# A change to a kernel

A Trainium2 kernel in Tile. Each change is traced through the code before it is run; then its result is given, and at the end why.

## The inputs

The reference program's inputs, by name, type and shape:

~~~text
L0_attn_a_batch: float32 [2, 2048, 256]
L0_attn_a_W_qkv: float32 [256, 768]
L0_attn_a_u_qkv: float32 [768]
L0_attn_a_sigma_qkv: float32 [1]
L0_attn_a_W_proj: float32 [256, 256]
L0_attn_a_u_proj: float32 [256]
L0_attn_a_sigma_proj: float32 [1]
L0_attn_b_W1: float32 [256, 256]
L0_attn_b_b1: float32 [256]
L0_attn_b_W2: float32 [16, 256]
L0_attn_b_b2: float32 [16]
L0_attn_b_W3: float32 [16, 256]
L0_attn_b_b3: float32 [16]
L0_attn_b_A: float32 [256, 16]
L0_ffn_gate_w: float32 [8, 256]
L0_ffn_gate_b: float32 [8]
L0_ffn_w1: float32 [8, 256, 256]
L0_ffn_b1: float32 [8, 256]
L0_ffn_w3: float32 [8, 256, 256]
L0_ffn_b3: float32 [8, 256]
L0_ffn_w2: float32 [8, 256, 256]
L0_ffn_b2: float32 [8, 256]
L0_ffn_ws1: float32 [512, 256]
L0_ffn_bs1: float32 [512]
L0_ffn_ws3: float32 [512, 256]
L0_ffn_bs3: float32 [512]
L0_ffn_ws2: float32 [256, 512]
L0_ffn_bs2: float32 [256]
~~~

## The kernel

This version passes the check below. Parts that the changes do not touch are left out, as marked.

~~~python
from contextlib import ExitStack
import concourse.bass as bass
import concourse.tile as tile
from concourse import mybir
from concourse._compat import with_exitstack
from concourse.masks import make_identity
F32 = mybir.dt.float32
BF16 = mybir.dt.bfloat16
I32 = mybir.dt.int32
AF = mybir.ActivationFunctionType
ALU = mybir.AluOpType
AX = mybir.AxisListType
PSUM = bass.MemoryType.PSUM
P = 128
D = 256
B = 2
N = 2048
H = 16
HD = 16
NG = 4
CH = 512
NB = CH // P
NCH = N // CH
TC = B * NCH
E = 8
TOPK = 2
SH = 512
NS = 16
NZ = D + 2 * NS
EPS = 1e-5
MASKED = -1e30
BLK = N // P
EB = (TOPK * N + E * (P - 1)) // P
WE = 3 * 2 * D
BE = 3 * D
XTS = 3
XNS = 4
FW = 8
WORDS = -(-EB // FW)
QTS = 6
KTS = NG * (NCH + 1)
LOW = -3e38
LAG = 3
@with_exitstack
def hybrid_block(
# ... lines 46 to 67 left out
):
    nc = tc.nc
    const = ctx.enter_context(tc.tile_pool(name="const", bufs=1))
    small = ctx.enter_context(tc.tile_pool(name="small", bufs=3))
    X = []
    for c in range(TC):
        t = const.tile([P, NB, D], F32, tag=f"x{c}", name=f"x{c}")
        X.append(t)
    def load_x(c):
        return X[c], x[c * CH:(c + 1) * CH, :].rearrange("(n p) d -> p n d", p=P)
    for c in range(2):
        nc.sync.dma_start(*load_x(c))
    ident = const.tile([P, P], F32, tag="ident", name="ident")
    make_identity(nc, ident)
    nhalf = const.tile([P, NB], F32, tag="nhalf", name="nhalf")
    nc.gpsimd.memset(nhalf, -0.5)
    def stat_steps(xc, nm, halves=False):
        st = small.tile([P, NB, 6], F32, tag="lnst", name=f"lnst_{nm}")
        mv = small.tile([P, NB, 2], F32, tag="lnmv", name=f"lnmv_{nm}")
        ve = small.tile([P, NB], F32, tag="lnve", name=f"lnve_{nm}")
        rs = small.tile([P, NB], F32, tag="lnrs", name=f"lnrs_{nm}")
        for i in range(NB):
            nc.vector.bn_stats(st[:, i, :], xc[:, i, :])
            nc.vector.bn_aggr(mv[:, i, :], st[:, i, :])
            if i == 1 and halves:
                yield 1
        nc.vector.tensor_scalar_add(ve, mv[:, :, 1], EPS)
        nc.gpsimd.tensor_tensor(rs, ve, nhalf, ALU.pow)
        yield 1
        return mv, rs
    def norm_steps(xc, xn, nm, stats=None, eng=None):
        mv, rs = stats or (yield from stat_steps(xc, nm))
        for i in range(NB):
            (eng or nc.vector).tensor_scalar(
                xn[:, i, :], xc[:, i, :], mv[:, i, 0:1], rs[:, i:i + 1], ALU.subtract, ALU.mult
            )
        yield 1
    def flip_steps(xn, xT, bank, nm):
        for d in range(2):
            ps = bank(f"flip_{nm}_{d}")
            for i in range(NB):
                nc.tensor.transpose(
                    ps[:, i * P:(i + 1) * P], xn[:, i, d * P:(d + 1) * P], ident
                )
            nc.scalar.copy(xT[:, d, :], ps)
            yield 1
    XS = [tc.dram_tile([EB * P, D], F32, name=f"xs{b}") for b in range(B)]
    YS = [tc.dram_tile([EB * P, D], F32, name=f"ys{b}") for b in range(B)]
    with tc.tile_pool(name="aw", bufs=1) as aw, ExitStack() as aw_ctx:
        maskq = aw.tile([P, CH], F32, tag="maskq", name="maskq")
        nc.gpsimd.memset(maskq, 0.0)
        nc.gpsimd.affine_select(
            out=maskq[:, CH - P:], in_=maskq[:, CH - P:], pattern=[[-1, P]],
            compare_op=ALU.is_ge, fill=MASKED, base=0, channel_multiplier=1,
        )
        junk = aw.tile([P, CH], BF16, tag="junk", name="junk")
        zeros = aw.tile([P, D], F32, tag="zeros", name="zeros")
        nc.gpsimd.memset(zeros, 0.0)
        later = [load_x(c) for c in range(2, TC)]
        later += [
            (t.rearrange("(p r) d -> p r d", p=P)[:, r, :], zeros) for t in XS for r in range(EB)
        ]
        heads = ident.rearrange("p (j r) -> p j r", r=32)
        kbias = aw.tile([P, 1], F32, tag="kbias", name="kbias")
        nc.vector.reduce_sum(kbias, heads[:, :, HD], axis=AX.X)
        qsel = aw.tile([P, 1], F32, tag="qsel", name="qsel")
        nc.vector.reduce_sum(qsel, heads[:, :, 0:HD], axis=AX.XY)
        nc.vector.tensor_scalar(qsel, qsel, HD ** -0.5, None, ALU.mult)
        nmax = []
        for i in range(2):
            t = aw.tile([P, NB, 32], F32, tag=f"nmax{i}", name=f"nmax{i}")
            nc.gpsimd.memset(t, 0.0)
            nmax.append(t)
        KT = []
        for i in range(KTS):
            t = aw.tile([P, CH], F32, tag=f"kT{i}", name=f"kT{i}")
            KT.append(t)
        V = []
        for c in range(NCH):
            t = aw.tile([P, NB, H, 32], F32, tag=f"v{c}", name=f"v{c}")
            V.append(t)
        ptp = aw_ctx.enter_context(tc.tile_pool(name="ptp", bufs=6))
        def wide(nm):
            return ptp.tile([P, 2, CH], F32, tag="pt", name=nm).rearrange("p a n -> p (a n)")
        def load_w(w_d, u_d, s_d, cols, nm):
            w = aw.tile([P, 2, cols], F32, tag=f"w_{nm}", name=f"w_{nm}")
            nc.scalar.dma_start(w, w_d.rearrange("(c p) n -> p c n", p=P))
            if cols > D:
                u = wide(f"u_{nm}")[:, 0:cols]
            else:
                u = aw.tile([P, cols], F32, tag="u", name=f"u_{nm}")
            nc.scalar.dma_start(u, u_d.partition_broadcast(P))
            sp = aw.tile([P, 1], F32, tag=f"sp_{nm}", name=f"sp_{nm}")
            nc.scalar.dma_start(sp, s_d.rearrange("a b -> (a b)").partition_broadcast(P))
            return w, u, sp
        loaded = load_w(wqkv, uqkv, sqkv, 3 * D, "qkv")
        w_qkv = loaded[0]
        ones = aw.tile([P, P], F32, tag="ones", name="ones")
        nc.gpsimd.memset(ones, 1.0)
        def spectral(w, u, sp, cols, nm, bank):
            n = cols // P
            v = aw.tile([P, 2], F32, tag=f"v_{nm}", name=f"v_{nm}")
            for c in range(2):
                nc.vector.tensor_tensor_reduce(
                    wide(f"t_{nm}_{c}")[:, 0:cols], w[:, c, :], u, 1.0, 0.0, ALU.mult, ALU.add, v[:, c:c + 1]
                )
            ps = bank(f"psr_{nm}")
            for m in range(n):
                for c in range(2):
                    nc.tensor.matmul(
                        ps[:, m:m + 1], w[:, c, m * P:(m + 1) * P], v[:, c:c + 1],
                        start=c == 0, stop=c == 1,
                    )
            r = aw.tile([P, n], F32, tag=f"r_{nm}", name=f"r_{nm}")
            nc.vector.tensor_copy(r, ps[:, 0:n])
            s = aw.tile([P, 2], F32, tag=f"s_{nm}", name=f"s_{nm}")
            nc.vector.tensor_mul(v, v, v)
            nc.vector.tensor_mul(r, r, r)
            nc.vector.reduce_sum(s[:, 0:1], v, axis=AX.X)
            nc.vector.reduce_sum(s[:, 1:2], r, axis=AX.X)
            ps = bank(f"pss_{nm}")
            nc.tensor.matmul(ps[:, 0:2], ones, s, start=True, stop=True)
            f = aw.tile([P, 1], F32, tag=f"f_{nm}", name=f"f_{nm}")
            ru = aw.tile([P, 1], F32, tag=f"ru_{nm}", name=f"ru_{nm}")
            nc.vector.reciprocal(f, ps[:, 0:1])
            nc.vector.tensor_mul(f, f, ps[:, 1:2])
            nc.gpsimd.tensor_tensor(ru, f, nhalf[:, 0:1], ALU.pow)
            nc.vector.tensor_mul(f, f, ru)
            nc.vector.reciprocal(f, f)
            nc.vector.tensor_mul(f, f, sp)
            return f
        with ExitStack() as ac:
            xnp = ac.enter_context(tc.tile_pool(name="xnp", bufs=1))
            xtp = ac.enter_context(tc.tile_pool(name="xtp", bufs=3))
            skp = ac.enter_context(tc.tile_pool(name="skp", bufs=2))
            qtp = ac.enter_context(tc.tile_pool(name="qtp", bufs=QTS))
            oap = ac.enter_context(tc.tile_pool(name="oap", bufs=2))
            otp = ac.enter_context(tc.tile_pool(name="otp", bufs=2))
            okp = ac.enter_context(tc.tile_pool(name="okp", bufs=1))
            ps_st = ac.enter_context(tc.tile_pool(name="ps_st", bufs=2, space=PSUM))
            ps_m = ac.enter_context(tc.tile_pool(name="ps_m", bufs=4, space=PSUM))
            xnT, kT, qT, otok = {}, {}, {}, {}
            factors, nk, stats = {}, [0], {}
            order = [[0, 1, 2, 3], [1, 2, 3, 0]]
            LAST = (1, 0)
            def bank(nm):
                return ps_m.tile([P, CH], F32, tag="mm", name=nm)
            def prepare(b, c, g):
                if g == 0:
                    xn = xnp.tile([P, NB, D], F32, tag="xn", name=f"xna_{b}_{c}")
                    yield from norm_steps(
                        X[b * NCH + c], xn, f"a{b}_{c}", stats.pop((b, c)), nc.gpsimd
                    )
                    t = xnT[b, c] = xtp.tile([P, 2, CH], F32, tag="xnT", name=f"xnTa_{b}_{c}")
                    yield from flip_steps(xn, t, bank, f"a{b}_{c}")
                ps = bank(f"psk_{b}_{g}_{c}")
                for d in range(2):
                    nc.tensor.matmul(
                        ps, w_qkv[:, d, g * P:(g + 1) * P], xnT[b, c][:, d, :],
                        start=d == 0, stop=d == 1,
                    )
                held = (b, c) == LAST
                qT[b, g, c] = qtp.tile(
                    [P, CH], F32, tag=f"qT{g}" if held else "qT", name=f"qT_{b}_{g}_{c}",
                    bufs=1 if held else QTS,
                )
                nc.scalar.activation(qT[b, g, c], ps, AF.Identity, scale=factors["q"])
                sk = skp.tile([P, CH], F32, tag="sk", name=f"sk_{b}_{g}_{c}")
                nc.scalar.activation(sk, ps, AF.Identity, scale=factors["k"])
                t = kT[b, g, c] = KT[nk[0] % KTS]
                if nk[0] < KTS:
                    nc.gpsimd.tensor_copy(t, kbias.to_broadcast([P, CH]))
                nk[0] += 1
                for j in range(4):
                    o = 32 * j + HD
                    nc.sync.dma_start(t[o - HD:o, :], sk[o:o + HD, :])
                yield
            def make_v(b, c, i):
                ps = bank(f"psv_{b}_{c}_{i}")
                for k in range(2):
                    for d in range(2):
# ... lines 249 to 253 left out
                nc.vector.tensor_scalar(
                    V[c][:, i:i + 2].rearrange("p n h r -> p (n h) r")[:, :, 0:HD],
                    ps.rearrange("p (n d) -> p n d", d=HD), factors["k"], None, ALU.mult,
                )
            class Maxima:
                def __init__(self, b, c, g):
                    self.unit, self.q = (b, c, g), qT[b, g, c]
                    self.part = small.tile(
                        [P, NB, 4, NCH], F32, tag="part", name=f"part_{b}_{g}_{c}"
                    )
                    self.full = [(kc, i) for kc in range(c) for i in range(NB)] + [(c, NB - 1)]
                    self.diag = [(c, i) for i in reversed(range(NB - 1))]
                    self.left = len(self.full) + len(self.diag)
                def pick(self, n):
                    self.left -= 1
                    for k, (_, i) in enumerate(self.diag):
                        if (i + 1) * P == n:
                            return self.diag.pop(k)
                    return self.full.pop(0) if self.full else self.diag.pop(0)
                def step(self, kc, i, j0):
                    b, c, g = self.unit
                    last = kc == c
                    n = (i + 1) * P if last else CH
                    pair = []
                    for j in range(j0, j0 + 2):
                        r = slice(32 * j, 32 * j + 32)
                        ps = bank(f"psm_{b}_{g}_{c}_{i}_{kc}_{j}")
                        nc.tensor.matmul(
                            ps[:, :n], self.q[r, i * P:(i + 1) * P], kT[b, g, kc][r, :n],
                            start=True, stop=True,
                        )
                        pair.append((j, ps))
                    for j, ps in pair:
                        m = self.part[:, i, j, kc:kc + 1]
                        if last:
# ... lines 289 to 291 left out
                            )
                        else:
                            nc.vector.reduce_max(m, ps[:, :n], axis=AX.X)
            def shift(b, c, g, part, t):
                nc.vector.tensor_reduce(
                    t[:, :, 0:4], part[:, :, :, 0:c + 1], AX.X, ALU.max, negate=True
                )
                tt = small.tile([P, NB * 32], F32, tag="nmt", name=f"nmt_{b}_{g}_{c}", bufs=2)
                nc.vector.transpose(tt, t.rearrange("p n r -> p (n r)"))
                rows = qT[b, g, c][HD::32, :].rearrange("j (n a t) -> j n a t", a=4, t=32)
                for a in range(4):
                    nc.sync.dma_start(
                        rows[:, :, a, :],
                        tt[32 * a:32 * a + 4, :].rearrange("j (n t) -> j n t", t=32),
                    )
            acc = {}
            def softmaxes(b, c, g):
                q = qT[b, g, c]
                for n, kb in enumerate([*range(NB * c, NB * (c + 1)), *range(NB * c)]):
                    diag = kb >= NB * c
                    off = (kb - NB * c) * P if diag else 0
                    ks = slice((kb % NB) * P, (kb % NB + 1) * P)
                    k = kT[b, g, kb // NB]
                    pts = []
                    for h in range(2):
                        st = ps_st.tile([P, 2, CH], F32, tag="st", name=f"st_{b}_{g}_{c}_{kb}_{h}")
                        for i in range(2):
                            r = slice(32 * (2 * h + i), 32 * (2 * h + i) + 32)
                            nc.tensor.matmul(
                                st[:, i, off:], k[r, ks], q[r, off:], start=True, stop=True
                            )
                        pt = ptp.tile([P, 2, CH], F32, tag="pt", name=f"pt_{b}_{g}_{c}_{kb}_{h}")
# ... lines 324 to 332 left out
            def values(b, c, g, n, kb, off, pts):
                o = bank(f"o_{b}_{g}_{c}_{kb}")
                for j in range(4):
                    nc.tensor.matmul(
                        o[32 * j:32 * j + 32, off:], V[kb // NB][:, kb % NB, 4 * g + j, :],
                        pts[j // 2][:, j % 2, off:], start=True, stop=True,
                    )
                if n == 0:
                    acc[b, c, g] = oap.tile([P, CH], F32, tag="oa", name=f"oa_{b}_{g}_{c}")
                    nc.scalar.copy(acc[b, c, g], o)
                else:
                    t = oap.tile([P, CH], F32, tag="op", name=f"op_{b}_{g}_{c}_{kb}", bufs=2)
# ... lines 345 to 347 left out
            def finish(b, c, g):
                ot = acc.pop((b, c, g))
                ps = bank(f"pso_{b}_{g}_{c}")
                for i in range(NB):
                    nc.tensor.transpose(ps[:, i * P:(i + 1) * P], ot[:, i * P:(i + 1) * P], ident)
                pv = ps.rearrange("p (m r) -> p m r", r=32)
                rc = small.tile([P, NB * 4], F32, tag="rc", name=f"rc_{b}_{g}_{c}")
                nc.vector.reciprocal(rc, pv[:, :, HD])
                if g == 0:
                    otok[b, c] = okp.tile([P, NB, NG, 4 * HD], F32, tag="otok", name=f"otok_{b}_{c}")
                nc.vector.tensor_tensor(
                    otok[b, c][:, :, g, :].rearrange("p n (j d) -> p n j d", d=HD),
                    pv[:, :, 0:HD].rearrange("p (n j) d -> p n j d", j=4),
                    rc.rearrange("p (n j) -> p n j", j=4).unsqueeze(3).to_broadcast([P, NB, 4, HD]),
                    ALU.mult,
                )
            def project(b, c, i, box):
                if i not in box:
                    tk = otok[b, c].rearrange("p n g e -> p n (g e)")
                    ps = bank(f"psf_{b}_{c}_{i}")
                    for k in range(2):
                        for d in range(2):
# ... lines 370 to 373 left out
                    box[i] = otp.tile([P, CH], F32, tag="oT", name=f"oT_{b}_{c}_{i}")
                    nc.scalar.copy(box[i], ps)
                    return
                pj = bank(f"psj_{b}_{c}_{i}")
                for k in range(2):
                    for d in range(2):
# ... lines 380 to 383 left out
                        )
                xs = X[b * NCH + c][:, i:i + 2, :].rearrange("p n d -> p (n d)")
                nc.vector.scalar_tensor_tensor(xs, pj, factors["p"], xs, ALU.mult, ALU.add)
            units = [(b, c, g) for b in range(B) for c in order[b] for g in range(NG)]
            def preparations(n):
                todo = [units[n + 1]] if n + 1 < len(units) else []
                todo = [u for u in todo if u[:2] != LAST]
                if units[n][:2] == (0, NCH - 1):
                    todo.append((*LAST, units[n][2]))
                return (
                    (s for u in todo for s in prepare(*u)),
                    sum(4 if u[2] == 0 else 1 for u in todo),
                )
            ahead = {}
            for n in range(len(units)):
                for u in ([units[n + 1]] if n + 1 < len(units) else []) + [
                    (*LAST, units[n][2])
                ] * (units[n][:2] == (0, NCH - 1)):
                    if u[2] == 0 and (u[:2] != LAST or n < NG * NCH):
                        ahead[n - 2] = u[:2]
            def statistics(b, c):
                stats[b, c] = yield from stat_steps(X[b * NCH + c], f"a{b}_{c}", True)
            def make_vs(b, c):
                todo = [(b, c, 0), (b, c, 2)] if (b, c) != LAST else []
                if b == LAST[0] and c == order[b][0]:
                    todo += [(*LAST, 0), (*LAST, 2)]
                for k, v in enumerate(todo):
                    after(k + 1, make_v, *v)
            tick = [0]
            due = []
            def after(k, fn, *args):
                due.append((tick[0] + k, fn, args))
            def proceed():
                tick[0] += 1
                now = [d for d in due if d[0] <= tick[0]]
                due[:] = [d for d in due if d[0] > tick[0]]
                for _, fn, args in now:
                    fn(*args)
            def count(c):
                return NB * (c + 1)
            ready, mx, sm, behind = {}, None, None, None
            nm, na = 0, 0
            ac.enter_context(tc.manual_schedule())
            for _ in statistics(*units[0][:2]):
                pass
            first = prepare(*units[0])
            for _ in range(3):
                next(first)
            f = factors["k"] = spectral(*loaded, 3 * D, "qkv", bank)
            factors["q"] = aw.tile([P, 1], F32, tag="fq", name="fq")
            nc.vector.tensor_mul(factors["q"], f, qsel)
            for _ in first:
                pass
            for t in V:
                nc.gpsimd.memset(t, 1.0)
            loaded = load_w(wproj, uproj, sproj, D, "proj")
            w_proj = loaded[0]
            coming, steps, stat = iter(()), 0, iter(())
            while na < len(units) or due or behind:
                cols, n_m = CH, CH
                run_a = na < len(units) and ready.get(na, tick[0] + 1) <= tick[0]
                run_m = nm < len(units) and nm - na < QTS - 1
                if run_a:
                    u = units[na]
                    if sm is None:
                        sm = softmaxes(*u)
                        left_a = count(u[1])
                        if u[2] == 0 and u[0] == 1:
                            make_vs(u[0], u[1])
                    done = count(u[1]) - left_a
                    cols = CH - done * P if done < NB else CH
                if run_m:
                    w = units[nm]
                    if mx is None:
                        for _ in coming:
                            pass
                        for _ in stat:
                            pass
                        mx = Maxima(*w)
                        coming, steps = preparations(nm)
                        if nm in ahead:
                            stat = statistics(*ahead[nm])
                        if w[2] == 0 and w[0] == 0:
                            after(mx.left - 1, make_v, w[0], w[1], 0)
                            after(mx.left, make_v, w[0], w[1], 2)
                    kc, i = mx.pick(cols)
                    n_m = (i + 1) * P if kc == w[1] else CH
                for h in range(2):
                    if run_a:
                        got = next(sm)
                    if run_m:
                        mx.step(kc, i, 2 - 2 * h)
                if behind:
                    values(*behind)
                    behind = None
                if run_a:
                    behind = (*u, *got)
                    left_a -= 1
                    if not left_a:
                        sm, na = None, na + 1
                        after(4, finish, *u)
                        if u[2] == NG - 1:
                            box = {}
                            for k, i in enumerate((0, 2, 0, 2)):
                                after(5 + k, project, u[0], u[1], i, box)
                if run_m:
                    small_set = n_m <= 256 or not run_a
                    if steps and (small_set or steps == 4 or mx.left <= steps + 1):
                        next(coming, None)
                        steps -= 1
                    elif small_set:
                        next(stat, None)
                    if nm == 1 and not mx.left:
                        factors["p"] = spectral(*loaded, D, "proj", bank)
                    if later:
                        nc.sync.dma_start(*later.pop(0))
                    if not mx.left:
                        shift(*w, mx.part, nmax[nm % 2])
                        ready[nm] = tick[0] + LAG
                        mx, nm = None, nm + 1
                proceed()
    fw = ctx.enter_context(tc.tile_pool(name="fw", bufs=1))
    cw = ctx.enter_context(tc.tile_pool(name="cw", bufs=1))
    ew = ctx.enter_context(tc.tile_pool(name="ew", bufs=3))
    rw = ctx.enter_context(tc.tile_pool(name="rw", bufs=2))
    ps_ab = ctx.enter_context(tc.tile_pool(name="ps_ab", bufs=4, space=PSUM))
    ps_y = ctx.enter_context(tc.tile_pool(name="ps_y", bufs=2, space=PSUM))
    ps_x = ctx.enter_context(tc.tile_pool(name="ps_x", bufs=2, space=PSUM))
    ctx.enter_context(tc.manual_schedule())
    def weight(src, shape, nm, eng):
        t = fw.tile(shape, F32, tag=nm, name=nm)
        eng.dma_start(t, src)
        return t
    def row(src, n, nm, eng):
        t = fw.tile([P, n], F32, tag=nm, name=nm)
        eng.dma_start(t, src.partition_broadcast(P))
        return t
    gw_s = weight(gw, [P, 2, E], "gw", nc.sync)
    gb_s = row(gb, E, "gb", nc.sync)
    ws1_s = weight(ws1, [P, 2, SH], "ws1", nc.sync)
    ws3_s = weight(ws3, [P, 2, SH], "ws3", nc.sync)
    bs1_s = weight(bs1, [P, 4], "bs1", nc.sync)
    bs3_s = weight(bs3, [P, 4], "bs3", nc.sync)
    bs2_s = row(bs2, D, "bs2", nc.sync)
    ws2_s = weight(ws2, [P, 4, D], "ws2", nc.sync)
    we_s = fw.tile([P, E * WE], F32, tag="we", name="we")
    for e in range(E):
        nc.sync.dma_start(we_s[:, e * WE:(e + 1) * WE], we[:, e, :])
    be_s = row(be, E * BE, "be", nc.sync)
    wz_s = weight(wz, [P, 2, NZ], "wz", nc.sync)
    bz_s = row(bz, NZ, "bz", nc.sync)
    before = fw.tile([P, E, E], F32, tag="before", name="before")
    nc.gpsimd.memset(before, 1.0)
# ... lines 537 to 540 left out
    tri = fw.tile([P, P], BF16, tag="tri", name="tri")
# ... lines 542 to 546 left out
    one = fw.tile([P, P], BF16, tag="one", name="one")
    nc.gpsimd.memset(one, 1.0)
    level = fw.tile([P, TOPK, E], F32, tag="level", name="level")
# ... lines 550 to 552 left out
    zero = fw.tile([P, E * BLK], BF16, tag="zero", name="zero")
    nc.gpsimd.memset(zero, 0.0)
    fill = fw.tile([P, E, BLK], F32, tag="fill", name="fill")
    for k in range(BLK):
        nc.gpsimd.memset(fill[:, :, k:k + 1], float(P * k))
    slot_j = fw.tile([1, WORDS * FW, E], F32, tag="slot_j", name="slot_j")
    for j in range(WORDS * FW):
        nc.gpsimd.memset(slot_j[:, j, :], float(j))
    place = fw.tile([1, WORDS, FW], F32, tag="place", name="place")
    for j in range(FW):
        nc.gpsimd.memset(place[:, :, j:j + 1], float(8 ** j))
    between = fw.tile([1, 1], F32, tag="between", name="between")
    def side_bank(nm):
        return ps_x.tile([P, CH], F32, tag="px", name=nm)
    scores, picks, sel, slots, gates, words = {}, {}, {}, {}, {}, {}
    xhat, xhatT = {}, {}
    live, held = [0], [0]
    added, mixed, sorted_, placed, joined, ran = set(), set(), set(), set(), set(), set()
    def feature_major(nm):
        while live[0] >= XTS:
            yield None
        live[0] += 1
        return cw.tile([P, 2, CH], F32, tag="xT", name=f"xT_{nm}", bufs=XTS)
    def token_major(nm):
        while held[0] >= XNS:
            yield None
        held[0] += 1
        return cw.tile([P, NB, D], F32, tag="xn", name=f"xn_{nm}", bufs=XNS)
    def normed(xc, xn, nm):
        st = small.tile([P, NB, 6], F32, tag="lnst", name=f"lnst_{nm}")
        mv = small.tile([P, NB, 2], F32, tag="lnmv", name=f"lnmv_{nm}")
        ve = small.tile([P, NB], F32, tag="lnve", name=f"lnve_{nm}")
        rs = small.tile([P, NB], F32, tag="lnrs", name=f"lnrs_{nm}")
# ... lines 586 to 594 left out
        for h in range(2):
            yield (0.75, 0, 0, 0)
            for i in range(2 * h, 2 * h + 2):
                nc.vector.tensor_scalar(
                    xn[:, i, :], xc[:, i, :], mv[:, i, 0:1], rs[:, i:i + 1],
                    ALU.subtract, ALU.mult,
                )
    def flipped(xn, xT, nm):
        yield (0, 1.2, 0.9, 0)
        for d in range(2):
            ps = side_bank(f"flip_{nm}_{d}")
            for i in range(NB):
                nc.tensor.transpose(
                    ps[:, i * P:(i + 1) * P], xn[:, i, d * P:(d + 1) * P], ident
                )
            nc.scalar.copy(xT[:, d, :], ps)
    def route(f, c):
        b, q = divmod(c, NCH)
        nm = f"{f}_{c}"
        while f == 1 and c not in mixed:
            yield None
        if q == 0:
            scores[f, b] = rw.tile([P, BLK, E], F32, tag="lg", name=f"lg_{f}_{b}", bufs=1)
            picks[f, b] = rw.tile([P, TOPK, BLK, E], F32, tag="pick", name=f"pick_{f}_{b}", bufs=1)
            sel[f, b] = rw.tile([P, E, BLK], BF16, tag="sel", name=f"sel_{f}_{b}", bufs=1)
        blk = slice(q * NB, (q + 1) * NB)
        xn = yield from token_major(f"f{nm}")
        yield from normed(X[c], xn, f"f{nm}")
        xhat[f, c] = xn
        yield (0, 0, 0, 2.4)
        nc.gpsimd.tensor_tensor(
            X[c], X[c], bs2_s.unsqueeze(1).to_broadcast([P, NB, D]), ALU.add
        )
        xT = yield from feature_major(f"f{nm}")
        yield from flipped(xn, xT, f"f{nm}")
        xhatT[f, c] = xT
        yield (0.2, 0, 1.8, 0)
# ... lines 632 to 639 left out
        nc.vector.tensor_tensor(
            lg, ps[:, :NB * E].rearrange("p (n e) -> p n e", e=E),
            gb_s.unsqueeze(1).to_broadcast([P, NB, E]), ALU.add,
        )
        yield (1.6, 0, 0, 0)
        ge = small.tile([P, NB, E, E], F32, tag="ge", name=f"ge_{nm}", bufs=2)
        nc.vector.tensor_tensor(
            ge, lg.unsqueeze(2).to_broadcast([P, NB, E, E]),
            lg.unsqueeze(3).to_broadcast([P, NB, E, E]), ALU.is_ge,
        )
        nc.vector.tensor_tensor(
            ge, ge, before.unsqueeze(1).to_broadcast([P, NB, E, E]), ALU.mult
        )
        up = small.tile([P, NB, E], F32, tag="rup", name=f"rup_{nm}", bufs=2)
        dn = small.tile([P, NB, E], F32, tag="rdn", name=f"rdn_{nm}", bufs=2)
# ... lines 655 to 659 left out
        for k in range(TOPK):
            nc.vector.tensor_tensor(
                pk[:, k, blk, :], up, level[:, k, :].unsqueeze(1).to_broadcast([P, NB, E]),
                ALU.is_equal,
            )
# ... lines 665 to 668 left out
    def sort(f, b):
        nm = f"{f}_{b}"
        s = sel[f, b].rearrange("p e n -> p (e n)")
        yield (0.8, 0, 0, 0)
        run = rw.tile([P, E * BLK], BF16, tag="run", name=f"run_{nm}", bufs=1)
# ... lines 674 to 677 left out
        n = E * BLK
        nc.tensor.matmul(ps[:, 0:n], tri, s, start=True, stop=False)
        nc.tensor.matmul(ps[:, 0:n], one, run, start=False, stop=True)
        nc.tensor.matmul(
            ps[:, n:n + E], one, run.rearrange("p (e n) -> p e n", e=E)[:, :, 0],
            start=True, stop=True,
        )
        u = rw.tile([P, E + 1], F32, tag="u", name=f"u_{nm}", bufs=1)
# ... lines 686 to 688 left out
        cnt = rw.tile([P, E], F32, tag="cnt", name=f"cnt_{nm}", bufs=1)
        nc.vector.tensor_tensor(cnt, u[:, 1:], u[:, 0:E], ALU.subtract)
        over = rw.tile([P, E, BLK], F32, tag="over", name=f"over_{nm}", bufs=1)
        nc.vector.tensor_tensor(
            over, cnt.unsqueeze(2).to_broadcast([P, E, BLK]), fill, ALU.is_gt
        )
        nbl = rw.tile([P, E], F32, tag="nbl", name=f"nbl_{nm}", bufs=1)
        nc.vector.reduce_sum(nbl, over, axis=AX.X)
        ex = rw.tile([P, E, E], F32, tag="ex", name=f"ex_{nm}", bufs=1)
        nc.vector.tensor_tensor(ex, before, nbl.unsqueeze(1).to_broadcast([P, E, E]), ALU.mult)
        yield (0.7, 0, 0, 0)
        base = rw.tile([P, E], F32, tag="base", name=f"base_{nm}", bufs=1)
        nc.vector.reduce_sum(base, ex, axis=AX.X)
        sh = rw.tile([P, E], F32, tag="sh", name=f"sh_{nm}", bufs=1)
        nc.vector.scalar_tensor_tensor(sh, base, float(P), u[:, 0:E], ALU.mult, ALU.subtract)
        pos = rw.tile([P, E, BLK], F32, tag="pos", name=f"pos_{nm}", bufs=1)
        nc.vector.tensor_tensor(
            pos, ps[:, 0:n].rearrange("p (e n) -> p e n", e=E),
            sh.unsqueeze(2).to_broadcast([P, E, BLK]), ALU.add,
        )
        yield (1.2, 0, 0, 0)
        at = rw.tile([P, TOPK, BLK], F32, tag="at", name=f"at_{nm}", bufs=1)
        pr = rw.tile([P, BLK, E], F32, tag="pr", name=f"pr_{nm}", bufs=1)
        slots[f, b] = rw.tile([P, TOPK, BLK], I32, tag="slot", name=f"slot_{nm}")
# ... lines 713 to 721 left out
        past = rw.tile([1, WORDS * FW, E], F32, tag="past", name=f"past_{nm}", bufs=1)
        nc.vector.tensor_tensor(
            past, slot_j, base[0:1].unsqueeze(1).to_broadcast([1, WORDS * FW, E]), ALU.is_ge
        )
        who = rw.tile([1, WORDS, FW], F32, tag="who", name=f"who_{nm}", bufs=1)
# ... lines 727 to 729 left out
        wf = rw.tile([1, WORDS], F32, tag="wf", name=f"wf_{nm}", bufs=1)
        nc.vector.reduce_sum(wf, who, axis=AX.X)
        words[f, b] = rw.tile([1, WORDS], I32, tag="words", name=f"words_{nm}")
        nc.vector.tensor_copy(words[f, b], wf)
    def weigh(f, b):
        nm = f"{f}_{b}"
        lg = scores[f, b]
        yield (0.6, 0.4, 0, 0)
        m = rw.tile([P, BLK], F32, tag="m", name=f"m_{nm}", bufs=1)
        nc.vector.reduce_max(m, lg, axis=AX.X)
        nc.vector.tensor_tensor(lg, lg, m.unsqueeze(2).to_broadcast([P, BLK, E]), ALU.subtract)
        nc.scalar.activation(lg, lg, AF.Exp)
        yield (1.5, 0, 0, 0)
        nc.vector.reduce_sum(m, lg, axis=AX.X)
        nc.vector.reciprocal(m, m)
        g = gates[f, b] = rw.tile([P, TOPK, BLK], F32, tag="gate", name=f"gate_{nm}")
        pr = rw.tile([P, BLK, E], F32, tag="prg", name=f"prg_{nm}", bufs=1)
        for k in range(TOPK):
            nc.vector.tensor_tensor(pr, picks[f, b][:, k], lg, ALU.mult)
            nc.vector.reduce_sum(g[:, k, :], pr, axis=AX.X)
        nc.vector.tensor_tensor(g, g, m.unsqueeze(1).to_broadcast([P, TOPK, BLK]), ALU.mult)
    def scatter(f, b):
        while (f, b) not in sorted_:
            yield None
        for c in range(NCH):
            for i in range(NB):
                for k in range(TOPK):
                    yield (0, 0, 0, 1.3)
                    n = c * NB + i
                    ins = nc.gpsimd.indirect_dma_start(
                        out=XS[b], out_offset=bass.IndirectOffsetOnAxis(
                            ap=slots[f, b][:, k, n:n + 1], axis=0
                        ),
                        in_=xhat[f, b * NCH + c][:, i, :], in_offset=None,
                    )
                    tc.declare_no_dep(ins.ins, group=f"sc{f}_{b}", reason="the slots differ")
# ... lines 766 to 771 left out
    def combine(f, c):
        b, q = divmod(c, NCH)
        while (f, b) not in ran:
            yield None
        got = {}
        for i in range(NB + 1):
            if i < NB:
                n = q * NB + i
                for k in range(TOPK):
                    yield (0, 0, 0, 1.3)
                    y = ew.tile([P, D], F32, tag="yg", name=f"yg_{f}_{c}_{i}_{k}", bufs=4)
                    nc.gpsimd.indirect_dma_start(
                        out=y, out_offset=None, in_=YS[b],
                        in_offset=bass.IndirectOffsetOnAxis(
                            ap=slots[f, b][:, k, n:n + 1], axis=0
                        ),
                    )
                    got[i, k] = y
            elif q == NCH - 1:
                yield (0, 0, 0, 1.5)
            if i > 0:
                yield (1.0, 0, 0, 0)
                n = q * NB + i - 1
                for k in range(TOPK):
                    nc.vector.scalar_tensor_tensor(
                        X[c][:, i - 1, :], got.pop((i - 1, k)), gates[f, b][:, k, n:n + 1],
                        X[c][:, i - 1, :], ALU.mult, ALU.add,
                    )
        if f == 0:
            joined.add(c)
            return
        while (f, c) not in added:
            yield None
        nc.sync.dma_start(
            out[c * CH:(c + 1) * CH, :].rearrange("(n p) d -> p n d", p=P), X[c]
        )
    def mixer(c):
# ... lines 809 to 811 left out
        xn = yield from token_major(f"b{c}")
# ... lines 813 to 815 left out
        z = cw.tile([P, NB, NZ], F32, tag="z", name=f"z_{c}")
# ... lines 817 to 828 left out
        t = cw.tile([P, NB, D], F32, tag="spt", name=f"spt_{c}")
        u = cw.tile([P, NB, D], F32, tag="spu", name=f"spu_{c}")
# ... lines 831 to 835 left out
        bcm = small.tile([P, NB, NS], F32, tag="bcm", name=f"bcm_{c}", bufs=2)
        bc = small.tile([P, NB], F32, tag="bc", name=f"bc_{c}", bufs=2)
# ... lines 838 to 857 left out
    def shared(f, c):
        nm = f"{f}_{c}"
        xT = xhatT.pop((f, c))
        h = []
        for i in range(4):
            cs = slice(i * P, (i + 1) * P)
            t = cw.tile([P, CH], F32, tag="hsh", name=f"hsh_{nm}_{i}", bufs=4)
            for w, side in ((ws1_s, 0), (ws3_s, 1)):
                ps = ps_ab.tile([P, CH], F32, tag="ab", name=f"s{side}_{nm}_{i}")
# ... lines 867 to 879 left out
        for n in range(NB // 2):
            ps = ps_y.tile([P, 2, D], F32, tag="py", name=f"sy_{nm}_{n}")
# ... lines 882 to 894 left out
    def routed(f, b):
        xs, turned, h, reg = {}, {}, {}, {}
        nm = f"{f}_{b}"
# ... lines 898 to 907 left out
        def expert(j, eng):
            return (ws[eng][j // FW] >> (3 * (j % FW))) & (E - 1)
        def load(j):
            if j < EB and j not in xs:
                xs[j] = ew.tile([P, D], F32, tag="xs", name=f"xs_{nm}_{j}", bufs=4)
                nc.sync.dma_start(xs[j], XS[b][j * P:(j + 1) * P, :])
        def turn(i):
# ... lines 915 to 917 left out
            ps = ps_ab.tile([P, 2, D], F32, tag="ab", name=f"tr_{nm}_{i}")
# ... lines 919 to 923 left out
            turned[i] = ew.tile([P, 2, D], F32, tag="turned", name=f"turned_{nm}_{i}", bufs=3)
            a, z = halves[0][1], halves[-1][1] + 1
            nc.scalar.copy(turned[i][:, a:z, :], ps[:, a:z, :])
        def up(j):
# ... lines 928 to 931 left out
            ps = ps_ab.tile([P, CH], F32, tag="ab", name=f"eu_{nm}_{j}")
# ... lines 933 to 938 left out
            a = ew.tile([P, CH], F32, tag="ea", name=f"ea_{nm}_{j}", bufs=2)
            nc.vector.tensor_add(a, ps, be_s[:, bass.ds(o, CH)])
            t = ew.tile([P, D], F32, tag="es", name=f"es_{nm}_{j}", bufs=3)
            nc.scalar.activation(t, a[:, 0:D], AF.Silu)
            h[j] = (t, a)
        def gate(j):
            if j < EB:
                t, a = h[j]
                nc.vector.tensor_tensor(t, t, a[:, D:], ALU.mult)
                h[j] = t
        def down(j):
# ... lines 950 to 953 left out
            ps = ps_y.tile([P, CH], F32, tag="py", name=f"ed_{nm}_{j}")
# ... lines 955 to 961 left out
            y = ew.tile([P, D], F32, tag="ey", name=f"ey_{nm}_{j}", bufs=2)
# ... lines 963 to 988 left out
    def chunks(b):
        return range(b * NCH, (b + 1) * NCH)
    def routing():
        for f, b in rows:
            for c in chunks(b):
                yield from route(f, c)
            yield from sort(f, b)
            yield from weigh(f, b)
    def moving():
        yield from scatter(0, 0)
        yield from scatter(0, 1)
        for f, b in rows[:2]:
            for c in chunks(b):
                yield from combine(f, c)
            yield from scatter(1, b)
        for c in range(TC):
            yield from combine(1, c)
    def mixing():
        for c in range(TC):
            yield from mixer(c)
    free = [0.0] * 4
    LEAD = (1.7, 1.3, 0.0, 2.7)
    AHEAD = (1.5, 1.5, 0.2, 2.7)
# ... lines 1012 to 1042 left out
    todo = list(rows)
# ... lines 1044 to 1046 left out
    while sides or todo or shares or mains:
        if "share" not in mains:
            fit = [s for s in shares if s in xhatT]
            wait = "experts" in mains or (todo and todo[0] in placed)
            if fit and (live[0] >= XTS or not wait):
                shares.remove(fit[0])
                mains["share"] = shared(*fit[0])
# ... lines 1054 to 1074 left out
    def rows(w):
        return w.reshape(w.shape[0] // P, P, w.shape[1]).transpose(1, 0, 2)
    def per_expert(w):
        wt = w.transpose(0, 2, 1)
        return wt.reshape(E, wt.shape[1] // P, P, wt.shape[2]).transpose(2, 0, 1, 3)
    w1, w3, w2 = (per_expert(a[f"ffn_{k}"]) for k in ("w1", "w3", "w2"))
    def joined(w):
        q, k, v = (w[..., i * D:(i + 1) * D] for i in range(3))
        qk = np.stack([t.reshape(*t.shape[:-1], H, HD) for t in (q, k)], axis=-2)
        return np.concatenate([qk.reshape(*w.shape[:-1], 2 * D), v], axis=-1)
# ... lines 1085 to 1107 left out
def kernel(**inputs):
# ... lines 1109 to 1113 left out
    for name, a in _laid_out(inputs).items():
        a = np.ascontiguousarray(a)
        arrays[f"in_{name}_dram"] = a
        args.append(
            nc.dram_tensor(
# ... lines 1119 to 1121 left out
    args.append(nc.dram_tensor("out_0_dram", (B * N, D), F32, kind="ExternalOutput").ap())
# ... lines 1123 to 1127 left out
~~~

## The check

Each version is built for the chip and then run in the instruction-level simulator with its race detector on. The run must end, and the outputs must be finite and agree with the reference within bounds. A version can fail by a data race, a semaphore race, a deadlock, NaN or inf, wrong values, a read of memory that it has not written, or a refusal by the build. The simulator fills memory that was never written with NaN and refuses most reads of bytes that still belong to an earlier tile. Tile gives a tile its slot at its first write; tiles of one tag take their slots in the order in which the code first writes them, while other ready work may be reordered; a deadlock over slots is found when the kernel is built.

## Change 1, to the kernel above

~~~diff
--- before.py
+++ after.py
@@ -39,6 +39,8 @@
 WORDS = -(-EB // FW)
 QTS = 6
 KTS = NG * (NCH + 1)
+KTE = 8
+EARLY = 8
 LOW = -3e38
 LAG = 3
 @with_exitstack
@@ -75,8 +77,9 @@
         X.append(t)
     def load_x(c):
         return X[c], x[c * CH:(c + 1) * CH, :].rearrange("(n p) d -> p n d", p=P)
-    for c in range(2):
-        nc.sync.dma_start(*load_x(c))
+    for h in range(2):
+        t, src = load_x(0)
+        nc.sync.dma_start(t[:, 2 * h:2 * h + 2, :], src[:, 2 * h:2 * h + 2, :])
     ident = const.tile([P, P], F32, tag="ident", name="ident")
     make_identity(nc, ident)
     nhalf = const.tile([P, NB], F32, tag="nhalf", name="nhalf")
@@ -114,6 +117,7 @@
     XS = [tc.dram_tile([EB * P, D], F32, name=f"xs{b}") for b in range(B)]
     YS = [tc.dram_tile([EB * P, D], F32, name=f"ys{b}") for b in range(B)]
     with tc.tile_pool(name="aw", bufs=1) as aw, ExitStack() as aw_ctx:
+        aw_ctx.enter_context(tc.manual_schedule())
         maskq = aw.tile([P, CH], F32, tag="maskq", name="maskq")
         nc.gpsimd.memset(maskq, 0.0)
         nc.gpsimd.affine_select(
@@ -141,6 +145,8 @@
         KT = []
         for i in range(KTS):
             t = aw.tile([P, CH], F32, tag=f"kT{i}", name=f"kT{i}")
+            if i < KTE:
+                nc.gpsimd.tensor_copy(t, kbias.to_broadcast([P, CH]))
             KT.append(t)
         V = []
         for c in range(NCH):
@@ -161,16 +167,18 @@
             nc.scalar.dma_start(sp, s_d.rearrange("a b -> (a b)").partition_broadcast(P))
             return w, u, sp
         loaded = load_w(wqkv, uqkv, sqkv, 3 * D, "qkv")
+        nc.scalar.dma_start(*load_x(1))
         w_qkv = loaded[0]
         ones = aw.tile([P, P], F32, tag="ones", name="ones")
         nc.gpsimd.memset(ones, 1.0)
-        def spectral(w, u, sp, cols, nm, bank):
+        def spectral(w, u, sp, cols, nm, bank, got):
             n = cols // P
             v = aw.tile([P, 2], F32, tag=f"v_{nm}", name=f"v_{nm}")
             for c in range(2):
                 nc.vector.tensor_tensor_reduce(
                     wide(f"t_{nm}_{c}")[:, 0:cols], w[:, c, :], u, 1.0, 0.0, ALU.mult, ALU.add, v[:, c:c + 1]
                 )
+            yield 1
             ps = bank(f"psr_{nm}")
             for m in range(n):
                 for c in range(2):
@@ -185,6 +193,7 @@
             nc.vector.tensor_mul(r, r, r)
             nc.vector.reduce_sum(s[:, 0:1], v, axis=AX.X)
             nc.vector.reduce_sum(s[:, 1:2], r, axis=AX.X)
+            yield 1
             ps = bank(f"pss_{nm}")
             nc.tensor.matmul(ps[:, 0:2], ones, s, start=True, stop=True)
             f = aw.tile([P, 1], F32, tag=f"f_{nm}", name=f"f_{nm}")
@@ -195,7 +204,8 @@
             nc.vector.tensor_mul(f, f, ru)
             nc.vector.reciprocal(f, f)
             nc.vector.tensor_mul(f, f, sp)
-            return f
+            got(f)
+            yield 1
         with ExitStack() as ac:
             xnp = ac.enter_context(tc.tile_pool(name="xnp", bufs=1))
             xtp = ac.enter_context(tc.tile_pool(name="xtp", bufs=3))
@@ -207,17 +217,14 @@
             ps_st = ac.enter_context(tc.tile_pool(name="ps_st", bufs=2, space=PSUM))
             ps_m = ac.enter_context(tc.tile_pool(name="ps_m", bufs=4, space=PSUM))
             xnT, kT, qT, otok = {}, {}, {}, {}
-            factors, nk, stats = {}, [0], {}
+            factors, nk, normed = {}, [0], {}
             order = [[0, 1, 2, 3], [1, 2, 3, 0]]
             LAST = (1, 0)
             def bank(nm):
                 return ps_m.tile([P, CH], F32, tag="mm", name=nm)
             def prepare(b, c, g):
                 if g == 0:
-                    xn = xnp.tile([P, NB, D], F32, tag="xn", name=f"xna_{b}_{c}")
-                    yield from norm_steps(
-                        X[b * NCH + c], xn, f"a{b}_{c}", stats.pop((b, c)), nc.gpsimd
-                    )
+                    xn = normed.pop((b, c))
                     t = xnT[b, c] = xtp.tile([P, 2, CH], F32, tag="xnT", name=f"xnTa_{b}_{c}")
                     yield from flip_steps(xn, t, bank, f"a{b}_{c}")
                 ps = bank(f"psk_{b}_{g}_{c}")
@@ -235,7 +242,7 @@
                 sk = skp.tile([P, CH], F32, tag="sk", name=f"sk_{b}_{g}_{c}")
                 nc.scalar.activation(sk, ps, AF.Identity, scale=factors["k"])
                 t = kT[b, g, c] = KT[nk[0] % KTS]
-                if nk[0] < KTS:
+                if KTE <= nk[0] < KTS:
                     nc.gpsimd.tensor_copy(t, kbias.to_broadcast([P, CH]))
                 nk[0] += 1
                 for j in range(4):
@@ -385,24 +392,32 @@
                 xs = X[b * NCH + c][:, i:i + 2, :].rearrange("p n d -> p (n d)")
                 nc.vector.scalar_tensor_tensor(xs, pj, factors["p"], xs, ALU.mult, ALU.add)
             units = [(b, c, g) for b in range(B) for c in order[b] for g in range(NG)]
+            def coming_to(n):
+                if n == EARLY:
+                    return []
+                k = n + 1 + (n < EARLY)
+                return units[k:k + 1]
             def preparations(n):
-                todo = [units[n + 1]] if n + 1 < len(units) else []
-                todo = [u for u in todo if u[:2] != LAST]
+                todo = [u for u in coming_to(n) if u[:2] != LAST]
                 if units[n][:2] == (0, NCH - 1):
                     todo.append((*LAST, units[n][2]))
                 return (
                     (s for u in todo for s in prepare(*u)),
-                    sum(4 if u[2] == 0 else 1 for u in todo),
+                    sum(3 if u[2] == 0 else 1 for u in todo),
                 )
             ahead = {}
             for n in range(len(units)):
-                for u in ([units[n + 1]] if n + 1 < len(units) else []) + [
-                    (*LAST, units[n][2])
-                ] * (units[n][:2] == (0, NCH - 1)):
+                for u in coming_to(n) + [(*LAST, units[n][2])] * (units[n][:2] == (0, NCH - 1)):
                     if u[2] == 0 and (u[:2] != LAST or n < NG * NCH):
-                        ahead[n - 2] = u[:2]
+                        ahead[n - 2 + (u[:2] == LAST)] = u[:2]
             def statistics(b, c):
-                stats[b, c] = yield from stat_steps(X[b * NCH + c], f"a{b}_{c}", True)
+                s = yield from stat_steps(X[b * NCH + c], f"a{b}_{c}", True)
+                xn = normed[b, c] = xnp.tile([P, NB, D], F32, tag="xn", name=f"xna_{b}_{c}")
+                if not (b or c):
+                    next(sigma)
+                yield from norm_steps(
+                    X[b * NCH + c], xn, f"a{b}_{c}", s, nc.gpsimd if b or c else nc.vector
+                )
             def make_vs(b, c):
                 todo = [(b, c, 0), (b, c, 2)] if (b, c) != LAST else []
                 if b == LAST[0] and c == order[b][0]:
@@ -423,26 +438,32 @@
                 return NB * (c + 1)
             ready, mx, sm, behind = {}, None, None, None
             nm, na = 0, 0
-            ac.enter_context(tc.manual_schedule())
+            def scaled(f):
+                factors["k"] = f
+                factors["q"] = aw.tile([P, 1], F32, tag="fq", name="fq")
+                nc.vector.tensor_mul(factors["q"], f, qsel)
+            sigma = spectral(*loaded, 3 * D, "qkv", bank, scaled)
             for _ in statistics(*units[0][:2]):
                 pass
+            next(sigma)
             first = prepare(*units[0])
-            for _ in range(3):
-                next(first)
-            f = factors["k"] = spectral(*loaded, 3 * D, "qkv", bank)
-            factors["q"] = aw.tile([P, 1], F32, tag="fq", name="fq")
-            nc.vector.tensor_mul(factors["q"], f, qsel)
+            next(first)
+            for _ in sigma:
+                pass
             for _ in first:
+                pass
+            for _ in prepare(*units[1]):
                 pass
             for t in V:
                 nc.gpsimd.memset(t, 1.0)
             loaded = load_w(wproj, uproj, sproj, D, "proj")
             w_proj = loaded[0]
+            sigma = spectral(*loaded, D, "proj", bank, lambda f: factors.update(p=f))
             coming, steps, stat = iter(()), 0, iter(())
             while na < len(units) or due or behind:
                 cols, n_m = CH, CH
                 run_a = na < len(units) and ready.get(na, tick[0] + 1) <= tick[0]
-                run_m = nm < len(units) and nm - na < QTS - 1
+                run_m = nm < len(units) and nm - na < QTS - 1 - (nm < EARLY)
                 if run_a:
                     u = units[na]
                     if sm is None:
@@ -488,13 +509,13 @@
                                 after(5 + k, project, u[0], u[1], i, box)
                 if run_m:
                     small_set = n_m <= 256 or not run_a
-                    if steps and (small_set or steps == 4 or mx.left <= steps + 1):
+                    if steps and (small_set or steps == 3 or mx.left <= steps + 1):
                         next(coming, None)
                         steps -= 1
                     elif small_set:
                         next(stat, None)
-                    if nm == 1 and not mx.left:
-                        factors["p"] = spectral(*loaded, D, "proj", bank)
+                    if nm == 2:
+                        next(sigma, None)
                     if later:
                         nc.sync.dma_start(*later.pop(0))
                     if not mx.left:
~~~

### Trace

1. Hunks in diff order.
- Constants KTE = 8 and EARLY = 8.
- X[0] loads in two halves on the sync queue, and X[1] leaves that loop.
- `manual_schedule` is entered in `aw_ctx` before the setup code, and its later entry in `ac` is removed.
- KT[0..7] are pre-filled from `kbias` in the setup loop.
- X[1] loads on the scalar queue.
- `spectral` becomes a generator with three yields and a callback `got`.
- `stats` gives way to a dict `normed`. The xn tile (pool xnp, one slot) is written in `statistics`, and `prepare` pops it.
- The fill in `prepare` is guarded by `KTE <= nk[0] < KTS`.
- `coming_to` prepares two units ahead below EARLY; the step count for g == 0 goes from 4 to 3; `ahead` shifts by one for LAST.
- The prologue is reordered around `sigma`, and unit 1 is prepared early.
- `run_m` is throttled by `- (nm < EARLY)`.
- The proj `spectral` runs in steps at nm == 2.

2. X loads. The halves `t[:, 0:2, :]` and `t[:, 2:4, :]` cover NB = 4. X[1] comes from `nc.scalar.dma_start(*load_x(1))`, and `later` holds c = 2..7, so every chunk is written once. X[1] is first read by `statistics(0,1)`, created at nm = 0, after that DMA in the code. X[4], for LAST, is the third pop of `later`, long before nm = 11. Closed.

3. Manual schedule over the setup: can program order make a cycle? GpSimd order is identity, memsets, masks, nmax, KT copies, `ones`. The KT copies wait for VectorE's `kbias`, which waits only for `ident`, issued earlier on GpSimd. The scalar queue carries loads alone. No instruction waits on a later one. The pools ptp and `ac` now open and close inside the schedule context, and the nesting is still last in, first out. The lines that implement that context are not printed, so no fault can be drawn from it.

4. KT fill. `kbias` is reduced before the KT loop. For nk = 0..7 the fill is in setup; for 8..19, `if KTE <= nk[0] < KTS` fills in `prepare`. All 20 tiles are filled once, before the `sk` DMAs overwrite their rows. Closed by that condition.

5. Which units are prepared? Units 0 and 1 in the prologue. n = 0 gives k = 2, n = 7 gives k = 9, n = 8 gives none, n = 9 gives 10, and n = 26 gives 27. Units 28..31 are LAST, filtered out, and prepared at n = 12..15. Nothing is skipped or doubled.

6. `ahead` and `normed`. n = 2 sees unit 4, so ahead[0] = (0,1). n = 6 gives ahead[4] = (0,2). n = 11 gives ahead[9] = (0,3). n = 12 gives LAST at ahead[12 - 2 + 1] = ahead[11]. n = 15 gives ahead[13] = (1,1), n = 19 gives ahead[17], n = 23 gives ahead[21]. Each key is filled during its nm and drained by `for _ in stat` at the start of the next unit. The pops come at nm = 2, 6, 11, 12, 15, 19 and 23, each after its fill. (0,0) is filled in the prologue. The later `def normed` rebinds the name in the same function, but only after the attention loop has ended, so the closures see the dict whenever they run.

7. xn has one slot. Could the new xn of LAST at nm = 11 be written in the code before the flips of (0,3), which are also at nm = 11? That would be a cycle over the slot. At nm = 11 `coming` has steps = 3, and the first tick runs flip 0 through `steps == 3`. `stat` advances only in `elif small_set`, and with steps nonzero a small set takes the first branch. So `stat` starts only once `coming` has spent its steps: flip 0, flip 1, then the matmuls. If neither finishes during the unit, the drain exhausts `coming` before `stat`. The transposes therefore precede the new write. The other tiles are at least two units apart. Closed by the if/elif order.

8. Step count. `prepare` for g == 0 yields twice in the flips and once at the end, which is 3. At n = 12 the sum is 1 + 3 = 4; `steps == 3` can then force a step after the first, and any leftover is drained. Consistent.

9. qT has six slots. Preparing unit n + 2 at nm = n < 8 needs unit n - 4 retired. `nm - na < QTS - 1 - (nm < EARLY)` means nm - na < 4, hence na >= n - 3, which is enough. At nm = 8 the drain of unit 9 needs unit 3 retired, and na >= 4 holds. At nm = 9 unit 10 needs unit 4, and na >= 5 holds. LAST has its own tags.

10. Does the pace change the reuse of KT? Maxima and softmaxes each take 4(c+1) ticks. Maxima finish unit 0 at tick 3, so softmax 0 runs on ticks 6..9, unit 4 on 26..33, unit 8 from 62 and unit 12 on 114..129. nm = 15 covers 144..159. By then the preparation order 0..12, 13, L0, 14, L1, 15, L2, 16, L3 puts L3 at index 20, which is KT[0]. Its last reader, unit 12, ended at tick 129. The lead of nm over na stays near 2, so the throttle never binds. KT[1] is reused at nm = 16, from tick 160, after unit 13 ends at 145.

11. xnT has three slots. (0,3) at nm = 11 takes the slot of (0,0), last needed by unit 3's preparation at nm = 1 and by make_v around tick 4. (1,0) at nm = 12 takes that of (0,1), whose last preparation is at nm = 5. (1,1) at nm = 15 takes that of (0,2). The lines inside `make_v` are partly left out; its call times are visible and precede these.

12. `spectral` for qkv. `statistics(0,0)` calls `next(sigma)` after `sigma` is bound, producing v. The prologue's `next(sigma)` runs psr and its copy; flip 0 follows; `for _ in sigma` runs pss and `scaled`. The remainder of `first` then reads factors["q"] and factors["k"], both set. Each bank is read before its yield, so no mm bank is held across other work.

13. `spectral` for proj. nm == 2 has four ticks, 8..11, hence four `next` calls for three yields, so `p` is set by tick 10. `project` first reads `factors["p"]` after unit 3's softmaxes end at tick 21. Its two `wide` tiles join tag pt beside two previous and two current tiles, making six. The previous pair was consumed by `values(*behind)` earlier in the same tick, so the next pair waits on issued work only. Part of `values` is left out, but its matmuls on `pts` are printed.

14. Engines and operands. The first norm moves to VectorE on SBUF tiles with [P,1] scalars, which the Trainium skill's VectorE page allows as per-partition operands. GpSimd touches only SBUF in the moved code, in keeping with the PSUM page's rule that it cannot reach PSUM. No tile grows.

15. Weighing. No step found a failure. The riskiest new access is the early write of the single xn slot for LAST at nm = 11, ordered by the `if steps ... elif small_set` pair and by the drain of `coming` before `stat`. The remaining doubt is the wider manual schedule, whose workings are not printed. The forecast is that the version passes.

Verdict before the run: it passes the check (chance of passing: 83 in 100).

### Result

The version passed the check. It also gave the right result on a Trainium2 chip.

## Why change 1 passed

A near version deadlocked:

~~~text
DeadlockException: Deadlock detected!
Tile xna_1_0_3181 (needed by I-3182, InstTensorScalarPtr from kernel.py::104) is waiting for a slot of tag 'xn' of pool 'xnp' (bufs=1); all of that tag's slots are held by xna_0_3_2560.
Tile op_0_1_2_7_3283 (needed by I-3284, InstTensorCopy from kernel.py::352) is waiting for a slot of tag 'op' of pool 'oap' (bufs=2); all of that tag's slots are held by op_0_1_2_5_3214, op_0_1_2_6_3251.
If the tiles on a line above must be live at the same time, raise bufs= for their tag or give some of them another tag.
  line 1144, in kernel: with tile.TileContext(nc) as tc:
~~~

From that version to this one:

~~~diff
--- before.py
+++ after.py
@@ -410,5 +410,5 @@
                 for u in coming_to(n) + [(*LAST, units[n][2])] * (units[n][:2] == (0, NCH - 1)):
                     if u[2] == 0 and (u[:2] != LAST or n < NG * NCH):
-                        ahead[n - 2] = u[:2]
+                        ahead[n - 2 + (u[:2] == LAST)] = u[:2]
             def statistics(b, c):
                 s = yield from stat_steps(X[b * NCH + c], f"a{b}_{c}", True)
~~~

The place most likely to break is pool `xnp`, which has one slot for tag `xn`. Moving the norm from `prepare` into `statistics` lets a new xn be written in the code before the old one's transposes, and under manual schedule such a write waits for instructions issued behind it.

Units[12] is (0,3,0), flipped at nm = 11; LAST is flipped at nm = 12. The near version's `ahead[n - 2] = u[:2]` put LAST's `statistics` at nm = 10. Its xn was therefore written by the drain opening nm = 11 at the latest, ahead of the (0,3) flips. The message says exactly this: `xna_1_0_3181` waits for tag `xn`, held by `xna_0_3_2560`. The waiting `op` tile is likely work queued behind that block.

`ahead[n - 2 + (u[:2] == LAST)]` moves LAST to nm = 11. There `if steps and (small_set or steps == 3 ...)` before `elif small_set: next(stat, None)` spends `coming`, both flips included, before `stat` moves. Failing that, the next unit drains `coming` first. The kernel before the change was safe because `prepare` wrote xn immediately before its flips.

The rule, from the check's text and the message: first writes of a tag follow code order, and a one-slot tag needs its holder's last reader issued first.

The trace in hindsight. Step 7 decided it: it asked whether LAST's xn could precede the (0,3) flips and closed that by the if/elif order and the drain; step 6 supplied the unit numbers.

Step 7 is false in one clause: "The other tiles are at least two units apart." LAST is flipped at nm = 12 and (1,1) is written at nm = 13, one unit later; (0,0) is flipped in the prologue and (0,1) starts at nm = 0. The drain of `coming` and the prologue order protect these.

Step 10's "stays near 2" is also false past nm = 15: the lead of nm over na reaches 3 at tick 176 and 4 at tick 316 (nm = 31, na = 27). That is still under the bound of 5, so the throttle indeed never binds.

The other counts hold on recount, including KT index 20, ticks 114..129 and 144..159, and the six pt tiles. Step 3 left the schedule context open, and steps 11 and 13 touched left-out lines of `make_v` and `values`; the passing build and runs settle these doubts for this version.

To carry over. When a tile's write is moved to an earlier step under manual schedule, list for its tag, unit by unit, the step of each write and of the previous tile's last read. With one slot, a write that comes earlier in the code than that read deadlocks if the read is, or depends on, an instruction queued behind the write; the safe order is each write later in the code than that read, including when both fall in the same unit.
